# A change to a kernel

A Trainium2 kernel in raw Bass. Each change is traced through the code before it is run; then its result is given, and at the end why.

## The inputs

The reference program's inputs, by name, type and shape:

~~~text
L0_attn_hidden_states: float32 [2, 512, 256]
L0_attn_Wq: float32 [256, 256]
L0_attn_Wk: float32 [256, 256]
L0_attn_Wv: float32 [256, 256]
L0_attn_Wo: float32 [256, 256]
L0_attn_o_norm_w: float32 [16]
L0_ffn_gate_w: float32 [256, 8]
L0_ffn_w_gate: float32 [8, 256, 176]
L0_ffn_w_up: float32 [8, 256, 176]
L0_ffn_w_down: float32 [8, 176, 256]
L0_ffn_sw_gate: float32 [256, 352]
L0_ffn_sw_up: float32 [256, 352]
L0_ffn_sw_down: float32 [352, 256]
L1_attn_Wl: float32 [256, 320]
L1_attn_bl: float32 [320]
L1_attn_Wr: float32 [256, 320]
L1_attn_br: float32 [320]
L1_attn_conv_w: float32 [4, 1, 320]
L1_attn_conv_b: float32 [320]
L1_attn_Wa: float32 [320, 320]
L1_attn_ba: float32 [320]
L1_attn_Wi: float32 [320, 320]
L1_attn_bi: float32 [320]
L1_attn_lam: float32 [320]
L1_attn_Wo: float32 [320, 256]
L1_attn_bo: float32 [256]
L1_ffn_select_weight: float32 [8, 256, 8]
L1_ffn_select_mean_diff: float32 [8, 256]
L1_ffn_imp_center: float32 [8]
L1_ffn_imp_slope: float32 [8]
L1_ffn_lora_update: float32 [8, 256, 8]
L1_ffn_lora_degen: float32 [8, 256, 8]
L1_ffn_bias_w: float32 [8, 256]
L1_ffn_debias_w: float32 [8, 256]
~~~

## The kernel

This version passes the check below. Parts that the changes do not touch are left out, as marked.

~~~python
from contextlib import ExitStack
import numpy as np
import concourse.bass as bass
from concourse import mybir
ALU = mybir.AluOpType
ACT = mybir.ActivationFunctionType
AX = mybir.AxisListType
F32 = mybir.dt.float32
F32R = mybir.dt.float32r
BF16 = mybir.dt.bfloat16
P = 128
B, S, D = 2, 512, 256
T = B * S // P
TB = S // P
KD = D // P
LN_EPS = 1e-5
NEG = -1e30
H, DH, BLK, TOPK = 16, 16, 32, 4
NBLK = S // BLK
GATE_ROW = NBLK + TOPK
# ... lines 21 to 37 left out
HT = -(-HID // P)
HP = HT * P
TAPS = 4
N_SEL, S_SEL, H_SEL = 8, 8, 8
FW = N_SEL * S_SEL + N_SEL * H_SEL + N_SEL
OW = N_SEL * H_SEL + N_SEL
# ... lines 44 to 59 left out
def spread(ap, axis, n):
    v = ap.unsqueeze(axis)
    shape = list(v.shape)
    shape[axis] = n
    return v.broadcast_to(shape)
# ... lines 65 to 67 left out
    def sb(self, name, shape, dt=F32):
        return self.ctx.enter_context(self.nc.sbuf_tensor(name, shape, dt))
    def ps(self, name, dt=F32):
        return self.ctx.enter_context(self.nc.psum_tensor(name, [P, 2048 // (4 if dt == F32 else 2)], dt))
    def sem(self, name):
        return self.ctx.enter_context(self.nc.semaphore(name))
def chain(eng, sem):
    done = [0]
    def link(ins):
        done[0] += 1
        ins.then_inc(sem, 1)
        eng.wait_ge(sem, done[0])
    return link
def split_matmul(pe, out, l_hi, l_lo, r_hi, r_lo, start, stop, skip=False):
    pe.matmul(out, l_hi, r_hi, start=start, stop=False, skip_group_check=skip)
    pe.matmul(out, l_hi, r_lo, start=False, stop=False, skip_group_check=skip)
    return pe.matmul(out, l_lo, r_hi, start=False, stop=stop, skip_group_check=skip)
def layer0(nc, a, x1, cst):
    ctx = ExitStack()
    with ctx:
        m = Mem(nc, ctx)
        ident, ident_b = cst["ident"], cst["ident_b"]
# ... lines 90 to 93 left out
        xn = x1
        xh = m.sb("xh", [P, KD, T * P], F32R)
        xl = m.sb("xl", [P, KD, T * P], F32R)
        bias = m.sb("bias", [P, T, H, NBLK], BF16)
        biasT = m.sb("biasT", [P, 2, 512], BF16)
        QS = m.sb("QS", [P, H, T * P], BF16)
        KS = m.sb("KS", [P, H, T * P], BF16)
# ... lines 101 to 113 left out
        gates = m.sb("gates", [P, TB - 1, H, GATE_ROW])
        top = m.sb("top", [P, H, 8])
# ... lines 116 to 157 left out
        bank = [m.ps(f"bank{i}") for i in range(8)]
# ... lines 159 to 165 left out
        half_done = m.sem("half_done")
        var_ready, rstd_ready, xn_ready = m.sem("var_ready"), m.sem("rstd_ready"), m.sem("xn_ready")
        xT_ready, xh_ready, xl_ready = m.sem("xT_ready"), m.sem("xh_ready"), m.sem("xl_ready")
# ... lines 169 to 171 left out
        qkT_ready, X_ready, H_ready, R1_ready, M_ready, L_ready = (
# ... lines 173 to 182 left out
        w_in = [m.sem("w_in0"), m.sem("w_in1")]
        wh_ready, wl_ready = m.sem("wh_ready"), m.sem("wl_ready")
# ... lines 185 to 188 left out
        A_ready, A_read, max_ready, maxT_ready, maxT_read, max_out = (
            m.sem(n) for n in ("A_ready", "A_read", "max_ready", "maxT_ready", "maxT_read", "max_out"))
# ... lines 191 to 196 left out
        def tokens(t, n=1):
            return slice(t * P, (t + n) * P)
# ... lines 199 to 205 left out
        def _(sp):
# ... lines 207 to 233 left out
            for b in range(B):
                for k in range(4):
# ... lines 236 to 246 left out
                    dst, done = ((QS, q_stacked), (KS, k_stacked))[which]
# ... lines 248 to 254 left out
            sp.dma_start(wo[:, :, :], a["w_o"].rearrange("(k p) n -> p k n", p=P)).then_inc(sem_wo, 16)
# ... lines 256 to 331 left out
        def _(act):
# ... lines 333 to 377 left out
            def half_silu(n):
                act.wait_ge(PV_done, NG * TB)
                act.wait_ge(y_read, 2 * (n + 1))
                act.activation(yth[:, n * TB:(n + 1) * TB, :], y[:, n * TB:(n + 1) * TB, :], ACT.Tanh,
                               scale=0.5).then_inc(yth_ready, 1)
            def slot(q):
# ... lines 384 to 388 left out
                for k in (2 * v, 2 * v + 1):
# ... lines 390 to 394 left out
                    act.activation(PT[:, k % 8, 0:n], bank[k % 2][:, 0:n], ACT.Exp,
                                   scale=float(DH) ** -0.5).then_inc(P_ready, 1)
            for s in range(STEPS):
# ... lines 398 to 416 left out
                for b in range(B):
                    if s == (MAX_SLOTS[b] + 1) // SLOTS:
                        act.wait_ge(maxT_ready, b + 1)
                        act.copy(msT[:, b, :], bank_b[2][0:48, 0:512]).then_inc(maxT_read, 1)
# ... lines 421 to 423 left out
            for n in range(2 * B):
                act.wait_ge(onT_ready, n + 1)
                act.copy(xh[:, n % 2, (n // 2) * S:(n // 2 + 1) * S], bank[n][:, :]).then_inc(onh_ready, 1)
        @block.vector
        def _(dve):
            link = chain(dve, dve_step)
            for b in range(B):
# ... lines 431 to 438 left out
                dve.tensor_scalar(ve[:, tb], mv[:, tb, 1], LN_EPS, None, ALU.add).then_inc(var_ready, 1)
            for b in range(B):
                dve.wait_ge(rstd_ready, b + 1)
                for t in range(b * TB, (b + 1) * TB):
                    dve.tensor_scalar(xn[:, t, :], x[:, t, :], mv[:, t, 0:1], rstd[:, t:t + 1],
                                      ALU.subtract, ALU.mult).then_inc(xn_ready, 1)
            for n in range(2 * B):
                b, c = n // 2, n % 2
                dve.wait_ge(xh_ready, n + 1)
                dve.tensor_tensor(xl[:, c, b * S:(b + 1) * S], bank[n][:, :],
                                  xh[:, c, b * S:(b + 1) * S].bitcast(F32), ALU.subtract).then_inc(xl_ready, 1)
# ... lines 450 to 463 left out
            def key_means_and_rests(b):
                for k in range(4):
# ... lines 466 to 472 left out
                    if n >= 2:
                        dve.wait_ge(L_ready, n - 1)
                    dve.tensor_tensor(R1[:, n % 2, :], X[:, k, :], parts[:, n % 2, 0, :],
                                      ALU.subtract).then_inc(R1_ready, 1)
# ... lines 477 to 483 left out
            def gates_in(b):
                for i in range(1, TB):
# ... lines 486 to 490 left out
                    dve.tensor_tensor(gates[:, i - 1, :, 0:NBLK],
                                      bank[4 + (i - 1) // 2][:, o:o + H * NBLK].rearrange("p (h n) -> p h n", n=NBLK),
                                      spread(gate_add[:, i, :], 1, H), ALU.add).then_inc(gate_read, 1)
            def select(t):
                b, i = t // TB, t % TB
                if i == 0:
                    dve.tensor_copy(bias[:, t, :, :], spread(future[:, :], 1, H)).then_inc(bias_ready, 1)
# ... lines 498 to 508 left out
            def router_in():
                dve.wait_ge(vg_read, T)
                link(dve.tensor_reduce(rm[:, 0, :], lg[:, :, :], AX.X, ALU.max))
                dve.tensor_tensor(rt[:, 0, :, :], lg[:, :, :], spread(rm[:, 0, :], 2, E), ALU.subtract).then_inc(e_in, 1)
            def router_out():
# ... lines 514 to 529 left out
                dve.tensor_tensor(cs[:, :, 2 * E:3 * E], rt[:, 3, :, :], cs[:, :, E:2 * E],
                                  ALU.subtract).then_inc(comb_ready, 1)
            def head_maxima(k):
# ... lines 533 to 535 left out
                dve.wait_ge(A_ready, k + 1)
# ... lines 537 to 539 left out
            def maxima_parts(b):
# ... lines 541 to 546 left out
                dve.tensor_tensor(ms[:, tb, 2, :], mr[:, 1, :, :], ms[:, tb, 1, :],
                                  ALU.subtract).then_inc(max_ready, 1)
# ... lines 549 to 596 left out
            def take_y(n):
                dve.wait_ge(down_done, (n + 1) * CH)
                for k in range(2):
                    dve.tensor_copy(y[:, n * TB + 2 * k:n * TB + 2 * k + 2, :],
                                    bank[6 + k][:, :].rearrange("p (t d) -> p t d", d=D)).then_inc(y_read, 1)
# ... lines 602 to 619 left out
            for s in range(STEPS):
# ... lines 621 to 624 left out
                dve.scalar_tensor_tensor(out=s2[:, :], in0=th[:, :], scalar=1.0, in1=bank[3][:, :],
                                         op0=ALU.add, op1=ALU.mult).then_inc(G_read, 1)
# ... lines 627 to 650 left out
            for n in range(2 * B):
                dve.wait_ge(onh_ready, n + 1)
                part = (slice(None), n % 2, slice((n // 2) * S, (n // 2 + 1) * S))
                dve.tensor_tensor(xl[part], bank[n][:, :], xh[part].bitcast(F32), ALU.subtract).then_inc(onl_ready, 1)
            silu_y(1)
            for t in range(T):
# ... lines 657 to 662 left out
                dve.tensor_tensor(x1[:, t, :], xr[:, t, :], y[:, t, :], ALU.add).then_inc(x1_ready, 1)
        @block.tensor
        def _(pe):
            pe.wait_ge(cst["ident_in"], 16)
            for n in range(2 * B):
# ... lines 668 to 671 left out
                ins.then_inc(xT_ready, 1)
            pe.wait_ge(wph_ready, 1)
            pe.wait_ge(wpl_ready, 1)
            def project(t):
                pe.wait_ge(xl_ready, 2 * (t // TB + 1))
# ... lines 677 to 687 left out
            def transpose_qk(b):
                pe.wait_ge(rope_ready, (b + 1) * TB)
                pe.wait_ge(xl_ready, 2 * B)
# ... lines 691 to 734 left out
            def scores_by_query(k):
# ... lines 736 to 749 left out
                ins.then_inc(A_ready, 1)
# ... lines 751 to 790 left out
            def gate_product(s):
                part = slice(s // CH * S, (s // CH + 1) * S)
                w = s % 3
                pe.wait_ge(wl_ready, s + 1)
# ... lines 795 to 863 left out
            for t in range(T):
                pe.wait_ge(onl_ready, 2 * (t // TB + 1))
                if t >= 2:
                    pe.wait_ge(x1_ready, t - 1)
                for c in range(KD):
                    ins = split_matmul(pe, bank[4 + t % 2][:, 0:D], xh[:, c, tokens(t)], xl[:, c, tokens(t)],
                                       wo_h[:, c, :], wo_l[:, c, :], c == 0, c == KD - 1)
                ins.then_inc(s_ready, 1)
def layer1(nc, a, x1, out, cst):
    ctx = ExitStack()
# ... lines 874 to 886 stand in the diff
        md = m.sb("md", [P, KD, 2 * N_SEL])
        w_g = m.sb("w_g", [OW, D])
        vec = m.sb("vec", [P, 10, HT])
        vec2 = m.sb("vec2", [P, 10, HT])
        sel_vec = m.sb("sel_vec", [P, 3, N_SEL])
        bo = m.sb("bo", [P, D])
        fmask = m.sb("fmask", [2 * N_SEL, FW])
        ones16 = m.sb("ones16", [2 * N_SEL, P])
# ... lines 895 to 897 left out
        mhalf = m.sb("mhalf1", [P, T])
        rstd = m.sb("rstd1", [P, T])
        xn = m.sb("xn1", [P, T, D])
        xsq = m.sb("xsq", [P, D])
        nsq = m.sb("nsq", [P, T])
        xh = m.sb("xh1", [P, KD, T * P], F32R)
        xl = m.sb("xl1", [P, KD, T * P], F32R)
# ... lines 905 to 919 stand in the diff
        fb = m.sb("fb", [P, FW])
        f1 = m.sb("f1", [P, T, N_SEL * S_SEL])
        z = m.sb("z", [P, 6, T, N_SEL])
        zm = m.sb("zm", [P, 3, T])
# ... lines 924 to 930 stand in the diff
            if name not in sems:
                sems[name] = m.sem("l1_" + name)
            return sems[name]
        w_in = {n: m.sem("in_" + n) for n in ("lr", "ai", "o", "f", "vec", "selc")}
        var_ready, rstd_ready, xn_ready, nsq_ready = (sem(n) for n in ("var", "rstd", "xn", "nsq"))
        xT_ready, xh_ready, xl_ready = sem("xT"), sem("xh"), sem("xl")
        wh_ready, wl_ready = sem("wh"), sem("wl")
        R_ready, rin_ready, u_ready, uh_ready, ul_ready = (
            sem(n) for n in ("R", "rin", "u", "uh", "ul"))
        vec_ready, vec_exp, vec_dve, vec_ln, half_done = (sem(n) for n in ("vecr", "vexp", "vdve", "vln", "half"))
        A_ready, I_ready, ta_ready, ti_ready, dec_ready, sqd_ready, om_ready, beta_ready = (
            sem(n) for n in ("A", "I", "ta", "ti", "dec", "sqd", "om", "beta"))
        L_ready, left_ready, prod_ready, ph_ready, pl_ready, O_ready = (
            sem(n) for n in ("L", "left", "prod", "ph", "pl", "O"))
        F_ready, F_read, fc_ready, fcm_ready, fb_ready, fb_read = (
# ... lines 946 to 952 stand in the diff
        block = ctx.enter_context(nc.Block())
        @block.sync
# ... lines 955 to 968 stand in the diff
            load(sel_vec[:, 2, :], a["c_rank"], "selc")
            load(bo[:, :], a["L1_attn_bo"].unsqueeze(0).broadcast_to([P, D]), "selc")
# ... lines 971 to 977 stand in the diff
            pool.memset(mhalf[:, :], -0.5).then_inc(half_done, 1)
            pool.memset(rin[:, :, 0:TAPS - 1], 0.0).then_inc(half_done, 1)
            pool.wait_ge(half_done, 1)
            for b in range(B):
                tb = slice(b * TB, (b + 1) * TB)
                pool.wait_ge(var_ready, b + 1)
# ... lines 984 to 1065 stand in the diff
            for b in range(B):
                for t in range(b * TB, (b + 1) * TB):
                    ins = dve.bn_stats(st[:, t, :], x1[:, t, :])
                link(ins)
                for t in range(b * TB, (b + 1) * TB):
                    ins = dve.bn_aggr(mv[:, t, :], st[:, t, :])
                link(ins)
                tb = slice(b * TB, (b + 1) * TB)
                dve.tensor_scalar(ve[:, tb], mv[:, tb, 1], LN_EPS, None, ALU.add).then_inc(var_ready, 1)
            for b in range(B):
                dve.wait_ge(rstd_ready, b + 1)
                for t in range(b * TB, (b + 1) * TB):
                    dve.tensor_scalar(xn[:, t, :], x1[:, t, :], mv[:, t, 0:1], rstd[:, t:t + 1],
                                      ALU.subtract, ALU.mult).then_inc(xn_ready, 1)
            dve.wait_ge(w_in["vec"], 16)
            link(dve.tensor_scalar(vec2[:, 8, :], vec[:, 5, :], -1.0, None, ALU.mult))
            dve.tensor_tensor(vec2[:, 0, :], vec[:, 5, :], vec2[:, 8, :], ALU.max).then_inc(vec_dve, 1)
            dve.wait_ge(vec_exp, 1)
            dve.tensor_scalar(vec2[:, 2, :], vec2[:, 1, :], 1.0, None, ALU.add).then_inc(vec_dve, 1)
# ... lines 1085 to 1095 left out
            dve.tensor_scalar(vec2[:, 6, :], vec2[:, 8, :], -4.0, None, ALU.mult)
            dve.tensor_scalar(vec2[:, 7, :], vec2[:, 8, :], -8.0, None, ALU.mult)
            dve.tensor_scalar(vec2[:, 4:6, :], vec[:, 3:5, :], 0.5, None, ALU.mult).then_inc(vec_ready, 1)
            for n in range(2 * B):
                b, c = n // 2, n % 2
                part = (slice(None), c, slice(b * S, (b + 1) * S))
                dve.wait_ge(xh_ready, n + 1)
                dve.tensor_copy(xT[part], bank[n][:, :])
# ... lines 1104 to 1131 stand in the diff
                NS = N_SEL * S_SEL
                link(dve.tensor_tensor(f1[:, :, :], Y[:, :, 0:NS], spread(fb[:, 0:NS], 1, T), ALU.subtract))
                link(dve.tensor_tensor(f1[:, :, :], f1[:, :, :], f1[:, :, :], ALU.mult))
                link(dve.tensor_reduce(z[:, 0, :, :].rearrange("p t n -> p (t n)"),
                                       f1[:, :, :].rearrange("p t (n s) -> p (t n) s", s=S_SEL), AX.X, ALU.add))
                link(dve.scalar_tensor_tensor(out=z[:, 1, :, :], in0=Y[:, :, 2 * NS:FW], scalar=-2.0,
                                              in1=spread(fb[:, 2 * NS:FW], 1, T), op0=ALU.mult, op1=ALU.add))
                link(dve.tensor_tensor(z[:, 1, :, :], z[:, 1, :, :], spread(nsq[:, :], 2, N_SEL), ALU.add))
                link(dve.reciprocal(z[:, 2, :, :], z[:, 1, :, :]))
                link(dve.tensor_tensor(z[:, 0, :, :], z[:, 0, :, :], z[:, 2, :, :], ALU.mult))
                dve.wait_ge(w_in["selc"], 16 * 5)
# ... lines 1143 to 1145 left out
            def edit_select():
# ... lines 1147 to 1151 left out
                link(dve.tensor_tensor(z[:, 3, :, :], z[:, 0, :, :], spread(zm[:, 1, :], 2, N_SEL), ALU.is_equal))
                link(dve.tensor_tensor(z[:, 4, :, :], z[:, 3, :, :], spread(sel_vec[:, 2, :], 1, T), ALU.mult))
                link(dve.tensor_reduce(zm[:, 2, :], z[:, 4, :, :], AX.X, ALU.max))
                link(dve.tensor_tensor(ZO[:, :, NS:OW], z[:, 4, :, :], spread(zm[:, 2, :], 2, N_SEL), ALU.is_equal))
                link(dve.tensor_tensor(f1[:, :, :], Y[:, :, NS:2 * NS], spread(fb[:, NS:2 * NS], 1, T), ALU.subtract))
                for t in range(T):
                    ins = dve.tensor_tensor(ZO[:, t, 0:NS].rearrange("p (n h) -> p n h", h=H_SEL),
# ... lines 1159 to 1204 stand in the diff
                b, c = n // 2, n % 2
                for i in range(TB):
# ... lines 1207 to 1303 stand in the diff
    pos = np.arange(S, dtype=f)
    inv = (1.0 / 10000.0 ** (np.arange(0, DH, 2).astype(f) / f(DH))).astype(f)
    ang = (pos[:, None] * inv).astype(f)
    cos, sin = np.cos(ang).astype(f), np.sin(ang).astype(f)
    tok = np.arange(P)
    def by_tile(v):
        return np.ascontiguousarray(v.reshape(TB, P, -1).transpose(1, 0, 2))
# ... lines 1311 to 1321 left out
    fmask = np.zeros((2 * N_SEL, FW), f)
# ... lines 1323 to 1341 left out
def _layout(v):
# ... lines 1343 to 1355 left out
    def side(w):
# ... lines 1357 to 1376 left out
def program(nc, a, out):
    with ExitStack() as ctx:
        m = Mem(nc, ctx)
        x1 = m.sb("x1", [P, T, D])
        cst = {"ident": m.sb("ident", [P, P]), "ident_b": m.sb("ident_b", [P, P], BF16),
               "ident_in": m.sem("ident_in")}
# ... lines 1383 to 1402 left out
~~~

## The check

Each version is built for the chip and then run in the instruction-level simulator with its race detector on. The run must end, and the outputs must be finite and agree with the reference within bounds. A version can fail by a data race, a semaphore race, a deadlock, NaN or inf, wrong values, a read of memory that it has not written, or a refusal by the build. The simulator fills memory that was never written with NaN and refuses most reads of bytes that still belong to an earlier tile.

## Change 1, to the kernel above

~~~diff
--- before.py
+++ after.py
@@ -874,13 +874,10 @@
     with ctx:
         m = Mem(nc, ctx)
         ident = cst["ident"]
-        w_lr = m.sb("w_lr", [P, KD, 2 * HP])
         w_lr_h = m.sb("w_lr_h", [P, KD, 2 * HP], F32R)
         w_lr_l = m.sb("w_lr_l", [P, KD, 2 * HP], F32R)
-        w_ai = m.sb("w_ai", [P, HT, 2 * HP])
         w_ai_h = m.sb("w_ai_h", [P, HT, 2 * HP], F32R)
         w_ai_l = m.sb("w_ai_l", [P, HT, 2 * HP], F32R)
-        w_o = m.sb("w_o", [P, HT, D])
         w_o_h = m.sb("w_o_h", [P, HT, D], F32R)
         w_o_l = m.sb("w_o_l", [P, HT, D], F32R)
         w_f = m.sb("w_f", [P, KD, FW])
@@ -905,15 +902,18 @@
         xT = m.sb("xT1", [P, KD, T * P])
         rin = m.sb("rin", [P, 2, TAPS - 1 + S])
         cv = m.sb("cv", [P, 2, S])
-        u = m.sb("u", [P, HT, S])
-        uh = m.sb("uh", [P, HT, S], F32R)
-        ul = m.sb("ul", [P, HT, S], F32R)
-        left = m.sb("left", [P, HT, S])
-        ta = m.sb("ta", [P, HT, S])
-        ti = m.sb("ti", [P, HT, S])
-        dec = m.sb("dec", [P, HT, S])
-        sqd = m.sb("sqd", [P, HT, S])
+        u = m.sb("u", [P, B, HT, S])
+        uh = m.sb("uh", [P, B, HT, S], F32R)
+        ul = m.sb("ul", [P, B, HT, S], F32R)
+        left = m.sb("left", [P, B, HT, S])
+        acts = m.sb("acts", [P, 4, HT * S])
+        ta, ti, dec, sqd = (acts[:, i, :].rearrange("p (k n) -> p k n", n=S) for i in range(4))
         drv = m.sb("drv", [P, HT, S])
+        ph = m.sb("ph", [P, HT, S], F32R)
+        pl = m.sb("pl", [P, HT, S], F32R)
+        w_lr = drv[:, :, :].rearrange("p k n -> p (k n)").rearrange("p (k n) -> p k n", n=2 * HP)
+        w_ai = acts[:, 0:2, :].rearrange("p a n -> p (a n)")[:, 0:HT * 2 * HP].rearrange("p (k n) -> p k n", n=2 * HP)
+        w_o = acts[:, 2, 0:HT * D].rearrange("p (k n) -> p k n", n=D)
         Y = m.sb("Y", [P, T, FW])
         fc = m.sb("fc", [2 * N_SEL, FW])
         fcm = m.sb("fcm", [2 * N_SEL, FW])
@@ -924,7 +924,8 @@
         ZO = m.sb("ZO", [P, T, OW])
         ZT = m.sb("ZT", [OW, T * P])
         ed = m.sb("ed", [P, T, D])
-        o1 = m.sb("o1", [P, T, D])
+        eth = xT[:, :, :].rearrange("p k n -> p (k n)").rearrange("p (t d) -> p t d", d=D)
+        o1 = [left[:, b, 0:2, :].rearrange("p a (i d) -> p (a i) d", d=D) for b in range(B)]
         bank = [m.ps(f"lbank{i}") for i in range(8)]
         sems = {}
         def sem(name):
@@ -946,7 +947,8 @@
             sem(n) for n in ("F", "Fread", "fc", "fcm", "fb", "fbread"))
         z_ready, ez_ready, ZO_ready, ZT_ready, ZT_read, D_ready, ed_ready, eth_ready, out_ready = (
             sem(n) for n in ("z", "ez", "ZO", "ZT", "ZTread", "Dg", "ed", "eth", "out"))
-        o_read = sem("o_read")
+        o_read, gated_ready = sem("o_read"), sem("gated")
+        tap_ready, edited, D_read = sem("tap"), sem("edited"), sem("Dread")
         dve_step, act_step, pool_step, stored = sem("dve_step"), sem("act_step"), sem("pool_step"), sem("stored")
         def tokens(t):
             return slice(t * P, (t + 1) * P)
@@ -955,14 +957,14 @@
         def _(sp):
             def load(dst, src, s):
                 sp.dma_start(dst, src).then_inc(w_in[s], 16)
-            load(w_lr[:, :, :], a["w_lr"].rearrange("(k p) n -> p k n", p=P), "lr")
+            load(w_lr, a["w_lr"].rearrange("(k p) n -> p k n", p=P), "lr")
             load(w_f[:, :, :], a["w_f"].rearrange("(k p) n -> p k n", p=P), "f")
             load(md[:, :, :], a["w_md"].rearrange("(k p) n -> p k n", p=P), "f")
             load(fmask[:, :], a["c_fmask"], "f")
             load(ones16[:, :], a["c_ones16"], "f")
             load(vec[:, :, :], a["vecs"], "vec")
-            load(w_ai[:, :, :], a["w_ai"].rearrange("(k p) n -> p k n", p=P), "ai")
-            load(w_o[:, :, :], a["w_o1"].rearrange("(k p) n -> p k n", p=P), "o")
+            load(w_ai, a["w_ai"].rearrange("(k p) n -> p k n", p=P), "ai")
+            load(w_o, a["w_o1"].rearrange("(k p) n -> p k n", p=P), "o")
             load(w_g[:, :], a["w_g"], "selc")
             load(sel_vec[:, 0, :], a["L1_ffn_imp_center"].unsqueeze(0).broadcast_to([P, N_SEL]), "selc")
             load(sel_vec[:, 1, :], a["L1_ffn_imp_slope"].unsqueeze(0).broadcast_to([P, N_SEL]), "selc")
@@ -971,7 +973,7 @@
             dst = out.rearrange("(t p) d -> p t d", p=P)
             for t in range(T):
                 sp.wait_ge(out_ready, t + 1)
-                sp.dma_start(dst[:, t, :], ed[:, t, :]).then_inc(stored, 16)
+                sp.dma_start(dst[:, t, :], o1[t // TB][:, t % TB, :]).then_inc(stored, 16)
             sp.wait_ge(stored, 16 * T)
         @block.gpsimd
         def _(pool):
@@ -984,82 +986,118 @@
                 pool.tensor_tensor(rstd[:, tb], ve[:, tb], mhalf[:, tb], ALU.pow).then_inc(rstd_ready, 1)
             for k, (lo, raw, hi) in enumerate(((w_lr_l, w_lr, w_lr_h), (w_ai_l, w_ai, w_ai_h), (w_o_l, w_o, w_o_h))):
                 pool.wait_ge(wh_ready, k + 1)
-                pool.tensor_tensor(lo[:, :, :], raw[:, :, :], hi[:, :, :].bitcast(F32), ALU.subtract).then_inc(wl_ready, 1)
-            for b in range(B):
-                pool.wait_ge(uh_ready, b + 1)
-                if b:
-                    pool.wait_ge(O_ready, TB)
-                pool.tensor_tensor(ul[:, :, :], u[:, :, :], uh[:, :, :].bitcast(F32), ALU.subtract).then_inc(ul_ready, 1)
-                pool.wait_ge(ph_ready, b + 1)
-                pool.wait_ge(I_ready, (b + 1) * HT)
-                pool.tensor_tensor(ul[:, :, :], drv[:, :, :], uh[:, :, :].bitcast(F32), ALU.subtract).then_inc(pl_ready, 1)
+                pool.tensor_tensor(lo[:, :, :], raw, hi[:, :, :].bitcast(F32), ALU.subtract).then_inc(wl_ready, 1)
+            def rests_of_u(b):
+                for p in range(HT):
+                    n = b * HT + p
+                    pool.wait_ge(uh_ready, n + 1)
+                    pool.tensor_tensor(ul[:, b, p, :], u[:, b, p, :], uh[:, b, p, :].bitcast(F32),
+                                       ALU.subtract).then_inc(ul_ready, 1)
+            def rests_of_products(b):
+                for p in range(HT):
+                    pool.wait_ge(ph_ready, b * HT + p + 1)
+                    if b:
+                        pool.wait_ge(O_ready, 1)
+                    pool.tensor_tensor(pl[:, p, :], drv[:, p, :], ph[:, p, :].bitcast(F32),
+                                       ALU.subtract).then_inc(pl_ready, 1)
+            rests_of_u(0)
+            rests_of_u(1)
+            rests_of_products(0)
+            rests_of_products(1)
+            for t in range(T):
+                pool.wait_ge(gated_ready, t + 1)
+                pool.tensor_tensor(o1[t // TB][:, t % TB, :], xn[:, t, :], x1[:, t, :], ALU.add).then_inc(out_ready, 1)
         @block.scalar
         def _(act):
             link = chain(act, act_step)
             act.wait_ge(w_in["lr"], 16)
-            act.copy(w_lr_h[:, :, :], w_lr[:, :, :]).then_inc(wh_ready, 1)
+            act.copy(w_lr_h[:, :, :], w_lr).then_inc(wh_ready, 1)
             act.wait_ge(vec_dve, 1)
             act.activation(vec2[:, 1, :], vec2[:, 0, :], ACT.Exp, scale=-1.0).then_inc(vec_exp, 1)
             act.wait_ge(vec_dve, 2)
             act.activation(vec2[:, 3, :], vec2[:, 2, :], ACT.Ln).then_inc(vec_ln, 1)
+            for n in range(2 * B):
+                b, c = n // 2, n % 2
+                act.wait_ge(xT_ready, n + 1)
+                act.copy(xh[:, c, b * S:(b + 1) * S], bank[n][:, :]).then_inc(xh_ready, 1)
+            act.wait_ge(half_done, 2)
+            def convolution_in(b):
+                for p in range(HT):
+                    n = b * HT + p
+                    act.wait_ge(R_ready, n + 1)
+                    if n >= 2:
+                        act.wait_ge(u_ready, n - 1)
+                    act.activation(rin[:, n % 2, TAPS - 1:], bank[4 + p][:, :], ACT.Identity,
+                                   bias=vec[:, 1, p:p + 1]).then_inc(rin_ready, 1)
+                    act.wait_ge(rin_ready, n + 1)
+                    act.activation(cv[:, n % 2, :], rin[:, n % 2, 0:S], ACT.Identity, scale=vec[:, 6, p:p + 1],
+                                   bias=vec[:, 2, p:p + 1]).then_inc(tap_ready, 1)
+            def split_u(b):
+                for p in range(HT):
+                    act.wait_ge(u_ready, b * HT + p + 1)
+                    act.copy(uh[:, b, p, :], u[:, b, p, :]).then_inc(uh_ready, 1)
+            def left_gelu(b):
+                for p in range(HT):
+                    act.wait_ge(L_ready, b * HT + p + 1)
+                    act.activation(left[:, b, p, :], bank[p][:, :], ACT.Gelu_apprx_tanh,
+                                   bias=vec[:, 0, p:p + 1]).then_inc(left_ready, 1)
+            def decays(b):
+                act.wait_ge(vec_ready, 1)
+                act.wait_ge(wl_ready, 3)
+                if b:
+                    act.wait_ge(prod_ready, HT)
+                for p in range(HT):
+                    n = b * HT + p
+                    act.wait_ge(A_ready, n + 1)
+                    act.activation(ta[:, p, :], bank[p][:, :], ACT.Tanh, scale=0.5,
+                                   bias=vec2[:, 4, p:p + 1]).then_inc(ta_ready, 1)
+                    act.wait_ge(ta_ready, n + 1)
+                    act.activation(sqd[:, p, :], ta[:, p, :], ACT.Exp, scale=vec2[:, 7, p:p + 1],
+                                   bias=vec2[:, 7, p:p + 1]).then_inc(sqd_ready, 1)
+                    act.activation(dec[:, p, :], ta[:, p, :], ACT.Exp, scale=vec2[:, 6, p:p + 1],
+                                   bias=vec2[:, 6, p:p + 1]).then_inc(dec_ready, 1)
+                for p in range(HT):
+                    act.wait_ge(om_ready, b * HT + p + 1)
+                    act.activation(sqd[:, p, :], sqd[:, p, :], ACT.Sqrt, scale=-1.0).then_inc(beta_ready, 1)
+                for p in range(HT):
+                    act.wait_ge(I_ready, b * HT + p + 1)
+                    act.activation(ti[:, p, :], bank[3 + p][:, :], ACT.Tanh, scale=0.5,
+                                   bias=vec2[:, 5, p:p + 1]).then_inc(ti_ready, 1)
+            def split_products(b):
+                for p in range(HT):
+                    act.wait_ge(prod_ready, b * HT + p + 1)
+                    if b:
+                        act.wait_ge(O_ready, 1)
+                    act.copy(ph[:, p, :], drv[:, p, :]).then_inc(ph_ready, 1)
+            def transposed_selection():
+                for n in range(2):
+                    act.wait_ge(ZT_ready, n + 1)
+                    act.copy(ZT[:, n * 512:(n + 1) * 512], bank[6 + n][0:OW, :]).then_inc(ZT_read, 1)
+            convolution_in(0)
+            act.wait_ge(w_in["ai"], 16)
+            act.copy(w_ai_h[:, :, :], w_ai).then_inc(wh_ready, 1)
+            split_u(0)
             for t in range(T):
                 act.wait_ge(xn_ready, t + 1)
                 if t:
                     act.wait_ge(nsq_ready, t)
                 act.activation(xsq[:, :], xn[:, t, :], ACT.Square, accum_out=nsq[:, t:t + 1]).then_inc(nsq_ready, 1)
-            for n in range(2 * B):
-                b, c = n // 2, n % 2
-                act.wait_ge(xT_ready, n + 1)
-                act.copy(xh[:, c, b * S:(b + 1) * S], bank[n][:, :]).then_inc(xh_ready, 1)
-            act.wait_ge(w_in["ai"], 16)
-            act.copy(w_ai_h[:, :, :], w_ai[:, :, :]).then_inc(wh_ready, 1)
             act.wait_ge(w_in["o"], 16)
-            act.copy(w_o_h[:, :, :], w_o[:, :, :]).then_inc(wh_ready, 1)
-            act.wait_ge(half_done, 2)
-            for b in range(B):
-                for p in range(HT):
-                    n = b * HT + p
-                    act.wait_ge(R_ready, n + 1)
-                    if n >= 2:
-                        act.wait_ge(u_ready, n - 1)
-                    act.activation(rin[:, n % 2, TAPS - 1:], bank[4 + n % 2][:, :], ACT.Identity,
-                                   bias=vec[:, 1, p:p + 1]).then_inc(rin_ready, 1)
-                act.wait_ge(u_ready, (b + 1) * HT)
-                if b:
-                    act.wait_ge(O_ready, TB)
-                act.copy(uh[:, :, :], u[:, :, :]).then_inc(uh_ready, 1)
-                act.wait_ge(vec_ready, 1)
-                if b:
-                    act.wait_ge(prod_ready, 1)
-                for p in range(HT):
-                    act.wait_ge(A_ready, b * HT + p + 1)
-                    act.activation(ta[:, p, :], bank[0][:, :], ACT.Tanh, scale=0.5,
-                                   bias=vec2[:, 4, p:p + 1]).then_inc(ta_ready, 1)
-                    act.wait_ge(I_ready, b * HT + p + 1)
-                    act.activation(ti[:, p, :], bank[1][:, :], ACT.Tanh, scale=0.5,
-                                   bias=vec2[:, 5, p:p + 1]).then_inc(ti_ready, 1)
-                    act.wait_ge(ta_ready, b * HT + p + 1)
-                    act.activation(dec[:, p, :], ta[:, p, :], ACT.Exp, scale=vec2[:, 6, p:p + 1],
-                                   bias=vec2[:, 6, p:p + 1]).then_inc(dec_ready, 1)
-                    act.activation(sqd[:, p, :], ta[:, p, :], ACT.Exp, scale=vec2[:, 7, p:p + 1],
-                                   bias=vec2[:, 7, p:p + 1]).then_inc(sqd_ready, 1)
-                act.wait_ge(om_ready, b + 1)
-                act.activation(sqd[:, :, :], sqd[:, :, :], ACT.Sqrt, scale=-1.0).then_inc(beta_ready, 1)
-                for p in range(HT):
-                    act.wait_ge(L_ready, b * HT + p + 1)
-                    act.activation(left[:, p, :], bank[2 + (b * HT + p) % 2][:, :], ACT.Gelu_apprx_tanh,
-                                   bias=vec[:, 0, p:p + 1]).then_inc(left_ready, 1)
-                act.wait_ge(prod_ready, b + 1)
-                act.wait_ge(I_ready, (b + 1) * HT)
-                act.copy(uh[:, :, :], drv[:, :, :]).then_inc(ph_ready, 1)
+            act.copy(w_o_h[:, :, :], w_o).then_inc(wh_ready, 1)
+            left_gelu(0)
+            convolution_in(1)
+            left_gelu(1)
+            split_u(1)
             act.wait_ge(z_ready, 1)
             act.activation(z[:, 2, :, :], z[:, 1, :, :], ACT.Exp, scale=-1.0).then_inc(ez_ready, 1)
-            for t in range(T):
-                act.wait_ge(ZT_ready, t + 1)
-                act.copy(ZT[:, tokens(t)], bank[6][0:OW, 0:P]).then_inc(ZT_read, 1)
+            decays(0)
+            transposed_selection()
+            split_products(0)
             for t in range(T):
                 act.wait_ge(ed_ready, t + 1)
-                act.activation(xn[:, t, :], ed[:, t, :], ACT.Tanh, scale=0.5).then_inc(eth_ready, 1)
+                act.activation(eth[:, t, :], ed[:, t, :], ACT.Tanh, scale=0.5).then_inc(eth_ready, 1)
+            decays(1)
+            split_products(1)
         @block.vector
         def _(dve):
             link = chain(dve, dve_step)
@@ -1104,28 +1142,21 @@
                 dve.tensor_tensor(xl[part], bank[n][:, :], xh[part].bitcast(F32), ALU.subtract).then_inc(xl_ready, 1)
             def conv(b, p):
                 n = b * HT + p
-                dve.wait_ge(rin_ready, n + 1)
-                if n:
-                    dve.wait_ge(u_ready, n)
-                if b and p == 0:
-                    dve.wait_ge(ul_ready, 1)
-                r = rin[:, n % 2, :]
-                link(dve.tensor_scalar(cv[:, 0, :], r[:, 0:S], vec[:, 6, p:p + 1], vec[:, 2, p:p + 1],
-                                       ALU.mult, ALU.add))
-                link(dve.scalar_tensor_tensor(out=cv[:, 1, :], in0=r[:, 1:S + 1], scalar=vec[:, 7, p:p + 1],
-                                              in1=cv[:, 0, :], op0=ALU.mult, op1=ALU.add))
-                link(dve.scalar_tensor_tensor(out=cv[:, 0, :], in0=r[:, 2:S + 2], scalar=vec[:, 8, p:p + 1],
-                                              in1=cv[:, 1, :], op0=ALU.mult, op1=ALU.add))
-                dve.scalar_tensor_tensor(out=u[:, p, :], in0=r[:, 3:S + 3], scalar=vec[:, 9, p:p + 1],
-                                         in1=cv[:, 0, :], op0=ALU.mult, op1=ALU.add).then_inc(u_ready, 1)
+                dve.wait_ge(tap_ready, n + 1)
+                r, c = rin[:, n % 2, :], cv[:, n % 2, :]
+                for k in (1, 2):
+                    link(dve.scalar_tensor_tensor(out=c, in0=r[:, k:S + k], scalar=vec[:, 6 + k, p:p + 1],
+                                                  in1=c, op0=ALU.mult, op1=ALU.add))
+                dve.scalar_tensor_tensor(out=u[:, b, p, :], in0=r[:, 3:S + 3], scalar=vec[:, 9, p:p + 1],
+                                         in1=c, op0=ALU.mult, op1=ALU.add).then_inc(u_ready, 1)
             def edit_in():
                 dve.wait_ge(fc_ready, 1)
-                dve.tensor_tensor(fcm[:, :], bank[6][0:2 * N_SEL, 0:FW], fmask[:, :], ALU.mult).then_inc(fcm_ready, 1)
+                dve.tensor_tensor(fcm[:, :], bank[7][0:2 * N_SEL, 0:FW], fmask[:, :], ALU.mult).then_inc(fcm_ready, 1)
                 dve.wait_ge(fb_ready, 1)
-                dve.tensor_copy(fb[:, :], bank[6][:, 0:FW]).then_inc(fb_read, 1)
+                dve.tensor_copy(fb[:, :], bank[7][:, 0:FW]).then_inc(fb_read, 1)
                 for t in range(T):
                     dve.wait_ge(F_ready, t + 1)
-                    dve.tensor_copy(Y[:, t, :], bank[6 + t % 2][:, 0:FW]).then_inc(F_read, 1)
+                    dve.tensor_copy(Y[:, t, :], bank[3 + t % 2 * 4][:, 0:FW]).then_inc(F_read, 1)
                 dve.wait_ge(F_read, T)
                 dve.wait_ge(fb_read, 1)
                 dve.wait_ge(nsq_ready, T)
@@ -1159,46 +1190,59 @@
                                             f1[:, t, :].rearrange("p (n h) -> p n h", h=H_SEL),
                                             spread(ZO[:, t, NS:OW], 2, H_SEL), ALU.mult)
                 ins.then_inc(ZO_ready, 1)
+            def recurrence(b):
+                for p in range(HT):
+                    dve.wait_ge(sqd_ready, b * HT + p + 1)
+                    dve.tensor_scalar(sqd[:, p, :], sqd[:, p, :], 1.0, -1e-12, ALU.subtract,
+                                      ALU.min).then_inc(om_ready, 1)
+                for p in range(HT):
+                    n = b * HT + p
+                    dve.wait_ge(ti_ready, n + 1)
+                    link(dve.scalar_tensor_tensor(out=ti[:, p, :], in0=ti[:, p, :], scalar=1.0, in1=u[:, b, p, :],
+                                                  op0=ALU.add, op1=ALU.mult))
+                    dve.wait_ge(beta_ready, n + 1)
+                    if b:
+                        dve.wait_ge(pl_ready, p + 1)
+                    link(dve.scalar_tensor_tensor(out=drv[:, p, :], in0=ti[:, p, :], scalar=0.5, in1=sqd[:, p, :],
+                                                  op0=ALU.mult, op1=ALU.mult))
+                    dve.wait_ge(dec_ready, n + 1)
+                    link(dve.tensor_tensor_scan(ti[:, p, :], dec[:, p, :], drv[:, p, :], 0.0, ALU.mult, ALU.add))
+                    dve.wait_ge(left_ready, n + 1)
+                    dve.tensor_tensor(drv[:, p, :], ti[:, p, :], left[:, b, p, :], ALU.mult).then_inc(prod_ready, 1)
+            def gated_out(b):
+                for k in range(2):
+                    dve.wait_ge(O_ready, b + 1)
+                    dve.tensor_tensor(o1[b][:, 2 * k:2 * k + 2, :], bank[6 + k][:, :].rearrange("p (t d) -> p t d", d=D),
+                                      spread(bo[:, :], 1, 2), ALU.add).then_inc(o_read, 1)
+                for t in range(b * TB, (b + 1) * TB):
+                    dve.wait_ge(o_read, 2 * b + (t % TB) // 2 + 1)
+                    dve.wait_ge(edited, t + 1)
+                    dve.scalar_tensor_tensor(out=xn[:, t, :], in0=o1[b][:, t % TB, :], scalar=0.5, in1=ed[:, t, :],
+                                             op0=ALU.mult, op1=ALU.mult).then_inc(gated_ready, 1)
             for p in range(HT):
                 conv(0, p)
             edit_in()
-            for b in range(B):
-                if b:
-                    for p in range(HT):
-                        conv(1, p)
-                dve.wait_ge(sqd_ready, (b + 1) * HT)
-                dve.tensor_scalar(sqd[:, :, :], sqd[:, :, :], 1.0, -1e-12, ALU.subtract, ALU.min).then_inc(om_ready, 1)
-                dve.wait_ge(ti_ready, (b + 1) * HT)
-                if b:
-                    dve.wait_ge(pl_ready, 1)
-                link(dve.scalar_tensor_tensor(out=ti[:, :, :], in0=ti[:, :, :], scalar=1.0, in1=u[:, :, :],
-                                              op0=ALU.add, op1=ALU.mult))
-                dve.wait_ge(beta_ready, b + 1)
-                link(dve.scalar_tensor_tensor(out=drv[:, :, :], in0=ti[:, :, :], scalar=0.5, in1=sqd[:, :, :],
-                                              op0=ALU.mult, op1=ALU.mult))
-                dve.wait_ge(dec_ready, (b + 1) * HT)
-                for p in range(HT):
-                    ins = dve.tensor_tensor_scan(ti[:, p, :], dec[:, p, :], drv[:, p, :], 0.0, ALU.mult, ALU.add)
-                link(ins)
-                dve.wait_ge(left_ready, (b + 1) * HT)
-                dve.tensor_tensor(drv[:, :, :], ti[:, :, :], left[:, :, :], ALU.mult).then_inc(prod_ready, 1)
-                for t in range(b * TB, (b + 1) * TB):
-                    dve.wait_ge(O_ready, t + 1)
-                    dve.tensor_tensor(o1[:, t, :], bank[6 + t % 2][:, 0:D], bo[:, :], ALU.add).then_inc(o_read, 1)
-            dve.wait_ge(o_read, T)
+            for p in range(HT):
+                conv(1, p)
+            dve.wait_ge(w_in["selc"], 16 * 5)
             edit_select()
+            recurrence(0)
             for t in range(T):
-                dve.wait_ge(D_ready, t + 1)
-                link(dve.tensor_tensor(ed[:, t, :], bank[4 + t % 2][:, 0:D], xn[:, t, :], ALU.subtract))
+                dve.wait_ge(D_ready, t // 2 + 1)
+                if t >= 2:
+                    dve.wait_ge(ed_ready, t - 1)
+                dve.tensor_tensor(ed[:, t, :], bank[6 + t // 2 % 2][:, t % 2 * D:(t % 2 + 1) * D], xn[:, t, :],
+                                  ALU.subtract).then_inc(D_read, 1)
+                dve.wait_ge(D_read, t + 1)
                 dve.scalar_tensor_tensor(out=ed[:, t, :], in0=ed[:, t, :], scalar=zm[:, 1, t:t + 1],
                                          in1=xn[:, t, :], op0=ALU.mult, op1=ALU.add).then_inc(ed_ready, 1)
             for t in range(T):
                 dve.wait_ge(eth_ready, t + 1)
-                link(dve.scalar_tensor_tensor(out=ed[:, t, :], in0=xn[:, t, :], scalar=1.0, in1=ed[:, t, :],
-                                              op0=ALU.add, op1=ALU.mult))
-                link(dve.scalar_tensor_tensor(out=xn[:, t, :], in0=o1[:, t, :], scalar=0.5, in1=ed[:, t, :],
-                                              op0=ALU.mult, op1=ALU.mult))
-                dve.tensor_tensor(ed[:, t, :], xn[:, t, :], x1[:, t, :], ALU.add).then_inc(out_ready, 1)
+                dve.scalar_tensor_tensor(out=ed[:, t, :], in0=eth[:, t, :], scalar=1.0, in1=ed[:, t, :],
+                                         op0=ALU.add, op1=ALU.mult).then_inc(edited, 1)
+            gated_out(0)
+            recurrence(1)
+            gated_out(1)
         @block.tensor
         def _(pe):
             for n in range(2 * B):
@@ -1207,97 +1251,90 @@
                     pe.wait_ge(xn_ready, b * TB + i + 1)
                     ins = pe.transpose(bank[n][:, i * P:(i + 1) * P], xn[:, b * TB + i, c * P:(c + 1) * P], ident[:, :])
                 ins.then_inc(xT_ready, 1)
-            def right_in(b):
-                pe.wait_ge(wl_ready, 1)
-                pe.wait_ge(xl_ready, 2 * (b + 1))
+            def branch_in(b, side, first_bank, done):
                 for p in range(HT):
-                    n = b * HT + p
-                    if n >= 2:
-                        pe.wait_ge(rin_ready, n - 1)
+                    w = slice(side * HP + p * P, side * HP + (p + 1) * P)
+                    if b and side:
+                        pe.wait_ge(rin_ready, p + 1)
+                    if b and not side:
+                        pe.wait_ge(left_ready, p + 1)
                     for k in range(KD):
-                        w = slice(HP + p * P, HP + (p + 1) * P)
-                        ins = split_matmul(pe, bank[4 + n % 2][:, :], w_lr_h[:, k, w], w_lr_l[:, k, w],
+                        ins = split_matmul(pe, bank[first_bank + p][:, :], w_lr_h[:, k, w], w_lr_l[:, k, w],
                                            xh[:, k, b * S:(b + 1) * S], xl[:, k, b * S:(b + 1) * S],
                                            k == 0, k == KD - 1)
-                    ins.then_inc(R_ready, 1)
-            def left_in(b):
-                for p in range(HT):
-                    n = b * HT + p
-                    if n >= 2:
-                        pe.wait_ge(left_ready, n - 1)
-                    w = slice(p * P, (p + 1) * P)
-                    for k in range(KD):
-                        ins = split_matmul(pe, bank[2 + n % 2][:, :], w_lr_h[:, k, w], w_lr_l[:, k, w],
-                                           xh[:, k, b * S:(b + 1) * S], xl[:, k, b * S:(b + 1) * S],
-                                           k == 0, k == KD - 1)
-                    ins.then_inc(L_ready, 1)
+                    ins.then_inc(done, 1)
             def gates(b):
                 pe.wait_ge(wl_ready, 2)
-                pe.wait_ge(ul_ready, b + 1)
-                for p in range(HT):
-                    n = b * HT + p
-                    if n:
-                        pe.wait_ge(ta_ready, n)
-                    for g, done in ((0, A_ready), (1, I_ready)):
-                        if g and n:
-                            pe.wait_ge(ti_ready, n)
+                if b == 0:
+                    pe.wait_ge(left_ready, B * HT)
+                    pe.wait_ge(rin_ready, B * HT)
+                    pe.wait_ge(F_read, T)
+                for g, done, read in ((0, A_ready, ta_ready), (1, I_ready, ti_ready)):
+                    for p in range(HT):
+                        if b:
+                            pe.wait_ge(read, p + 1)
                         w = slice(g * HP + p * P, g * HP + (p + 1) * P)
                         for k in range(HT):
-                            ins = split_matmul(pe, bank[g][:, :], w_ai_h[:, k, w], w_ai_l[:, k, w],
-                                               uh[:, k, :], ul[:, k, :], k == 0, k == HT - 1)
+                            pe.wait_ge(ul_ready, b * HT + k + 1)
+                            ins = split_matmul(pe, bank[3 * g + p][:, :], w_ai_h[:, k, w], w_ai_l[:, k, w],
+                                               uh[:, b, k, :], ul[:, b, k, :], k == 0, k == HT - 1)
                         ins.then_inc(done, 1)
             def mix_out(b):
                 pe.wait_ge(wl_ready, 3)
-                pe.wait_ge(pl_ready, b + 1)
-                for i in range(TB):
-                    t = b * TB + i
-                    if t >= 2:
-                        pe.wait_ge(o_read, t - 1)
-                    if t == 0:
-                        pe.wait_ge(F_read, T)
-                    for k in range(HT):
-                        ins = split_matmul(pe, bank[6 + t % 2][:, 0:D],
-                                           uh[:, k, tokens(i)], ul[:, k, tokens(i)], w_o_h[:, k, :], w_o_l[:, k, :],
-                                           k == 0, k == HT - 1)
-                    ins.then_inc(O_ready, 1)
+                pe.wait_ge(D_read, T)
+                if b:
+                    pe.wait_ge(o_read, 2)
+                for k in range(HT):
+                    pe.wait_ge(pl_ready, b * HT + k + 1)
+                    for i in range(TB):
+                        ins = split_matmul(pe, bank[6 + i // 2][:, i % 2 * D:(i % 2 + 1) * D],
+                                           ph[:, k, tokens(i)], pl[:, k, tokens(i)], w_o_h[:, k, :], w_o_l[:, k, :],
+                                           k == 0 and i % 2 == 0, k == HT - 1, skip=True)
+                ins.then_inc(O_ready, 1)
             def edit_products():
                 pe.wait_ge(w_in["f"], 64)
                 for k in range(KD):
-                    ins = pe.matmul(bank[6][0:2 * N_SEL, 0:FW], md[:, k, :], w_f[:, k, :],
+                    ins = pe.matmul(bank[7][0:2 * N_SEL, 0:FW], md[:, k, :], w_f[:, k, :],
                                     start=(k == 0), stop=(k == KD - 1))
                 ins.then_inc(fc_ready, 1)
                 pe.wait_ge(fcm_ready, 1)
-                pe.matmul(bank[6][:, 0:FW], ones16[:, :], fcm[:, :], start=True, stop=True).then_inc(fb_ready, 1)
+                pe.matmul(bank[7][:, 0:FW], ones16[:, :], fcm[:, :], start=True, stop=True).then_inc(fb_ready, 1)
                 pe.wait_ge(fb_read, 1)
                 for t in range(T):
                     if t >= 2:
                         pe.wait_ge(F_read, t - 1)
                     for k in range(KD):
-                        ins = pe.matmul(bank[6 + t % 2][:, 0:FW], xT[:, k, tokens(t)], w_f[:, k, :],
+                        ins = pe.matmul(bank[3 + t % 2 * 4][:, 0:FW], xT[:, k, tokens(t)], w_f[:, k, :],
                                         start=(k == 0), stop=(k == KD - 1))
                     ins.then_inc(F_ready, 1)
-            right_in(0)
+            def edit_update():
+                pe.wait_ge(ZO_ready, 1)
+                for t in range(T):
+                    ins = pe.transpose(bank[6 + t // TB][0:OW, t % TB * P:(t % TB + 1) * P], ZO[:, t, :], ident[:, :])
+                    if t % TB == TB - 1:
+                        ins.then_inc(ZT_ready, 1)
+                pe.wait_ge(w_in["selc"], 16 * 5)
+                pe.wait_ge(ZT_read, 2)
+                for n in range(TB):
+                    if n >= 2:
+                        pe.wait_ge(D_read, 2 * (n - 1))
+                    for t in (2 * n, 2 * n + 1):
+                        ins = pe.matmul(bank[6 + n % 2][:, t % 2 * D:(t % 2 + 1) * D], ZT[:, tokens(t)], w_g[:, :],
+                                        start=True, stop=True)
+                    ins.then_inc(D_ready, 1)
+            pe.wait_ge(wl_ready, 1)
+            pe.wait_ge(xl_ready, 2)
+            branch_in(0, 1, 4, R_ready)
             pe.wait_ge(xl_ready, 2 * B)
+            branch_in(0, 0, 0, L_ready)
             edit_products()
+            branch_in(1, 1, 4, R_ready)
+            branch_in(1, 0, 0, L_ready)
             gates(0)
-            left_in(0)
-            right_in(1)
+            edit_update()
+            gates(1)
             mix_out(0)
-            gates(1)
-            left_in(1)
             mix_out(1)
-            pe.wait_ge(ZO_ready, 1)
-            pe.wait_ge(o_read, T)
-            for t in range(T):
-                if t:
-                    pe.wait_ge(ZT_read, t)
-                pe.transpose(bank[6][0:OW, 0:P], ZO[:, t, :], ident[:, :]).then_inc(ZT_ready, 1)
-            pe.wait_ge(w_in["selc"], 16 * 5)
-            pe.wait_ge(ZT_read, T)
-            for t in range(T):
-                if t >= 2:
-                    pe.wait_ge(ed_ready, t - 1)
-                pe.matmul(bank[4 + t % 2][:, 0:D], ZT[:, tokens(t)], w_g[:, :], start=True, stop=True).then_inc(D_ready, 1)
 _OUTS = [((2, 512, 256), 'float32')]
 def _constants():
     f, bf = np.float32, np.dtype("bfloat16")
~~~

### Trace

1. Hunks in order.
- Buffers: `w_lr`, `w_ai`, `w_o` lose their tiles. `u`, `uh`, `ul`, `left` gain a B axis. `acts` holds `ta`, `ti`, `dec`, `sqd`. `ph`, `pl` are new. `w_lr` lies on `drv`, `w_ai` on acts 0:2, `w_o` on acts 2. `eth` lies on `xT`, `o1[b]` on `left[:, b, 0:2]`.
- Semaphores: `gated`, `tap`, `edited`, `Dread` are new.
- SP: loads go to the views; the store reads `o1`.
- Pool: rests per p, then the final add.
- Scalar: reordered; first tap, per-p decays, splits.
- Vector: `conv` shortened, F reads from banks 3 and 7, `recurrence`, `gated_out`.
- Tensor: `branch_in`, `gates` on banks 0 to 5, `mix_out` in half banks, `edit_update`, new order.

2. Shapes. Banks `3 * g + p` and `4 + p` fit HT = 3, HP = 384; the HID line is left out. `w_lr` needs 2*768 = 1536 = 3*512 elements, exact. `w_ai` needs 2304 of 3072. `w_o` needs 768 of 1536. `eth`: 2*1024 = 8*256. `o1[b]`: strides 512 and 256 merge to four rows of 256. All views are legal.

3. Space, bytes per partition. Constants and x1: 8192+512+256 = 8960. Split weights: 12288+18432+6144 = 36864, giving 45824. `w_f`, `md`, `w_g`, `vec`, `vec2`, `sel_vec`, `bo`, `fmask`, `ones16`: 4656, giving 50480. Statistics about 352, then `xn` 8192, `xsq`, `nsq` 1056, `xh`+`xl` 16384, `xT` 8192: 84656. `rin` 4120, `cv` 4096: 92872. The four doubled tiles 49152: 142024. `acts` 24576, `drv` 6144, `ph`+`pl` 12288: 185032. `Y` 4352, `fc`, `fcm`, `fb` 1632, `f1` 2048, `z` 1536, `zm` 96: 194696. `ZO` 2304, `ZT` 4096, `ed` 8192: 209288. The Trainium skill, on its SBUF page, gives about 208 KiB usable, 212992 bytes. The margin is 3704; padding of some 45 tiles by under 32 bytes each stays below it. A few declarations are unseen, so some risk remains.

4. Are raw weights overwritten before both reads? `decays` has `act.wait_ge(wl_ready, 3)` before writing `ta`, so Pool has finished all three subtractions, each after its `wh_ready`. `drv` is first written by Vector after `beta_ready` 1, which follows that wait. Closed for all three views.

5. Convolution, n = 0, 2, 5. n = 0: `rin` slot 0, then own wait `rin_ready` 1, `cv` slot 0, `tap_ready` 1. n = 2 reuses slot 0 after `u_ready` 1, so conv 0 has finished, and conv 0 itself waited for tap 0. n = 5 waits for `u_ready` 4, conv 3. The Vector steps in place on `c` are linked. `half_done` 2 covers the pad.

6. Banks of the first branches. `branch_in(0, 1, 4)` writes 4, 5, 6 while 0 to 3 hold transposes. `branch_in(0, 0, 0)` follows `xl_ready` 4, which is past the reads by Scalar and Vector. `edit_products` uses 7, then 3 and 7: t = 0 takes bank 3, free by `xl_ready` 4; t = 1 takes 7 after `fb_read`; t = 7 takes 7 after `F_read` 6. The Vector reads `bank[3 + t % 2 * 4]`, the same. For b = 1, bank 4+p waits for `rin_ready` p+1 and bank p for `left_ready` p+1, the matching reads.

7. Gates. b = 0 waits for `left_ready` 6, `rin_ready` 6, `F_read` 8, freeing all eight banks. b = 1 waits per p on `ta_ready` or `ti_ready`, readers of bank p and 3+p. `ul_ready` b*3+k+1 matches Pool's order.

8. Edit update. Four transposes fill bank 6 to 512 columns, `ZT_ready` 1; four fill bank 7, `ZT_ready` 2. Scalar reads each whole. After `ZT_read` 2, n = 0 writes bank 6 halves, n = 1 bank 7; n = 2 waits for `D_read` 2, n = 3 for 4. Does the second `start=True` harm the first half? The PSUM page of the Trainium skill says `first_mm` clears bits, not data, and each half is a complete product, so no. Vector t = 5 waits for `D_ready` 3 and reads bank 6's upper half, written by n = 2.

9. `mix_out` accumulates two groups in one bank. For k = 0, i = 0 starts and clears the bank's bits; i = 1 has no start and finds its columns clear, so its first product overwrites and the rest add. i = 2, 3 do so in bank 7. k = 1, 2 only add. This is the idiom that page allows for disjoint columns. Entry waits for `D_read` 8; b = 1 waits for `o_read` 2, both readers of b = 0.

10. Recurrence reuse. For b = 1, `decays` waits for `prod_ready` 3, so every Vector read of `ti`, `dec`, `sqd` is over. `drv[p]` waits for `pl_ready` p+1, which follows `ph_ready`, so both readers are done. `ph` and `pl` for b = 1 wait for `O_ready` 1, now once per batch. The scan is linked before `drv` is rewritten. `om_ready`, `beta_ready`, `ti_ready` count to 3 then 6, as waited.

11. New aliases at the tail. `eth` overwrites `xT` after `ed_ready`; the Vector waited for `F_read` 8 much earlier, behind all F products that read `xT`. `o1[b]` overwrites `left[b]` after `O_ready` b+1, which needs all three products of that batch. `xn[t]` is rewritten after `edited` t+1, behind `eth_ready` and `ed_ready`; the squares ended by `nsq_ready` 8. Pool reads `xn` and writes `o1` only after `gated_ready` t+1, all SBUF; the store waits for `out_ready`. The algebra is still x1 + 0.5 * o1 * edited.

12. Does anything wait in a circle? Scalar: conv 0, `uh` 0, squares, `w_o`, left 0, conv 1, left 1, `uh` 1, z exp. The Vector reaches `z_ready` inside the edit before conv 1, needing squares and F. `edit_select` needs the exp, which needs conv 1, already done. Scalar's `decays(0)` needs gates(0), whose rests come from Pool after `wh_ready` 3. `recurrence(0)` then frees D reads; Tensor reaches gates(1) and mix_out(0), needing `pl_ready` 3 from Pool's `rests_of_products(0)`, which follows `split_products(0)`, issued before the `ed` tanh. `gated_out(0)` needs `O_ready` 1; `recurrence(1)` needs decays(1), whose gates(1) stands before mix_out(0). Pool's last add comes after the products of b = 1, and no Vector wait depends on it. No cycle.

13. Weighing: no printed line fails. The riskiest new access is `o1` on `left`, closed by `dve.wait_ge(O_ready, b + 1)`; next the half-bank accumulation, closed by `k == 0 and i % 2 == 0`. The remaining doubt is the narrow space margin and the lines left out. The forecast is a pass.

Verdict before the run: it passes the check (chance of passing: 87 in 100).

### Result

The version passed the check.

## Why change 1 passed

A near version was refused by the build:

~~~text
AssertionError: ran out of SBUF while allocating tensor o1 (dt.float32[128, 8, 256]); need 8192B, have 3520B (base=225824, top=229344)
  line 1438, in kernel: program(nc, args, out.rearrange("b s d -> (b s) d"))
  line 1422, in program: layer1(nc, a, x1, out, cst)
  line 928, in layer1: o1 = m.sb("o1", [P, T, D])
  line 69, in sb: return self.ctx.enter_context(self.nc.sbuf_tensor(name, shape, dt))
~~~

From that version to this one:

~~~diff
--- before.py
+++ after.py
@@ -926,5 +926,5 @@
         ed = m.sb("ed", [P, T, D])
         eth = xT[:, :, :].rearrange("p k n -> p (k n)").rearrange("p (t d) -> p t d", d=D)
-        o1 = m.sb("o1", [P, T, D])
+        o1 = [left[:, b, 0:2, :].rearrange("p a (i d) -> p (a i) d", d=D) for b in range(B)]
         bank = [m.ps(f"lbank{i}") for i in range(8)]
         sems = {}
@@ -974,5 +974,5 @@
             for t in range(T):
                 sp.wait_ge(out_ready, t + 1)
-                sp.dma_start(dst[:, t, :], o1[:, t, :]).then_inc(stored, 16)
+                sp.dma_start(dst[:, t, :], o1[t // TB][:, t % TB, :]).then_inc(stored, 16)
             sp.wait_ge(stored, 16 * T)
         @block.gpsimd
@@ -1007,5 +1007,5 @@
             for t in range(T):
                 pool.wait_ge(gated_ready, t + 1)
-                pool.tensor_tensor(o1[:, t, :], xn[:, t, :], x1[:, t, :], ALU.add).then_inc(out_ready, 1)
+                pool.tensor_tensor(o1[t // TB][:, t % TB, :], xn[:, t, :], x1[:, t, :], ALU.add).then_inc(out_ready, 1)
         @block.scalar
         def _(act):
@@ -1213,11 +1213,10 @@
                 for k in range(2):
                     dve.wait_ge(O_ready, b + 1)
-                    t = b * TB + 2 * k
-                    dve.tensor_tensor(o1[:, t:t + 2, :], bank[6 + k][:, :].rearrange("p (t d) -> p t d", d=D),
+                    dve.tensor_tensor(o1[b][:, 2 * k:2 * k + 2, :], bank[6 + k][:, :].rearrange("p (t d) -> p t d", d=D),
                                       spread(bo[:, :], 1, 2), ALU.add).then_inc(o_read, 1)
                 for t in range(b * TB, (b + 1) * TB):
                     dve.wait_ge(o_read, 2 * b + (t % TB) // 2 + 1)
                     dve.wait_ge(edited, t + 1)
-                    dve.scalar_tensor_tensor(out=xn[:, t, :], in0=o1[:, t, :], scalar=0.5, in1=ed[:, t, :],
+                    dve.scalar_tensor_tensor(out=xn[:, t, :], in0=o1[b][:, t % TB, :], scalar=0.5, in1=ed[:, t, :],
                                              op0=ALU.mult, op1=ALU.mult).then_inc(gated_ready, 1)
             for p in range(HT):
~~~

Space is the tightest place. The change doubles `u`, `uh`, `ul` and `left` to 12288 bytes each and adds `ph` and `pl`, while the raw weights become views. The near version kept `o1 = m.sb("o1", [P, T, D])`, which needs 8192 bytes. The message says 3520 were left below the top of 229344, so the allocator refused it. The rule comes from the message.

The passing version differs in `o1 = [left[:, b, 0:2, :]...]`, which allocates nothing. All other tiles are the same, so the 3520 bytes stay free.

The view is sound only if `left[b]` is dead when `o1[b]` is written. `gated_out` waits with `dve.wait_ge(O_ready, b + 1)`. `O_ready` follows all of batch b's `pl_ready` waits in `mix_out`. Those follow the `ph_ready` and `prod_ready` steps, and `prod_ready` marks the product that reads `left[:, b, p, :]`. Batch 1's Gelu writes go to `left[:, 1]`, a separate part.

The store reads `o1` only after `out_ready`, which Pool's final add raises.

The near run shows only the space limit. A version without the `O_ready` wait was not run, and the pass settles nothing about the chip.

The trace in hindsight. The forecast was right. Step 3 decided the space question and step 11 the alias. Step 3's total of 209288 recounts correctly. The message's base of 225824 exceeds it by 16536, which is 16384 plus 152; the 16384 is likely the 16 KiB scratch. The stated 3704 is before padding; the builder had 3520 free. The result settles the doubt about space. Step 12 placed `z_ready` and the need of `edit_select` for the exp in lines left out; the pass agrees with that order but does not show the lines.

To carry over. When tiles are doubled and others become views to pay for it, add up the bytes per partition against the build limit, and for each view find the wait that puts its first write after the last read of the old contents.
